# Pairing the mask loads and scan-row stores of two tiles into one DMA in the main edge loop

A Trainium2 kernel in raw Bass, reviewed for correctness before it was run.

## The reference

~~~python
import numpy as np
import jax
import jax.numpy as jnp
def _softmax(x, axis=-1):
    return jax.nn.softmax(x, axis=axis)
def _gelu(x):
    return jax.nn.gelu(x, approximate=True)
def _silu(x):
    return jax.nn.silu(x)
def _sigmoid(x):
    return jax.nn.sigmoid(x)
def _layernorm(x, axis=-1, eps=1e-05):
    m = jnp.mean(x, axis=axis, keepdims=True)
    v = jnp.var(x, axis=axis, keepdims=True)
    return (x - m) / jnp.sqrt(v + eps)
def _scatter_add(tgt, idx, src, axis=0):
    return tgt.at[idx].add(src)
def _segment_sum(src, seg, n):
    return jax.ops.segment_sum(src, seg, n)
kernel_name = 'mk_gnn_preln_d1_gnn_r8_bfe1f3'
def setup_inputs(seed: int=0):
    np.random.seed(seed)
    _w = jnp.asarray
    def _rec_inputs():
        import jax
        import jax.numpy as jnp
        _gk = jax.random.key(seed)
        x = -0.000202 + 1 * jax.random.normal(jax.random.fold_in(_gk, 1), (6250, 128), jnp.float32)
        src = jax.random.randint(jax.random.fold_in(_gk, 2), (100000,), 0, 6250, jnp.int32)
        dst = jax.random.randint(jax.random.fold_in(_gk, 3), (100000,), 0, 6250, jnp.int32)
        _o = jnp.argsort(dst, stable=True)
        src = src[_o]
        dst = dst[_o]
        edge_attr_64 = 0.000189758 + 1.00013 * jax.random.normal(jax.random.fold_in(_gk, 11), (100000, 64), jnp.float32)
        return (x, src, dst, edge_attr_64)
    x, src, dst, edge_attr_64 = _rec_inputs()
    def _L0_gnn_setup():
        import jax, jax.numpy as jnp
        import numpy as np
        NODE_DIM, EDGE_DIM, OUT_DIM = (128, 64, 128)
        N_NODES, N_EDGES = (6250, 100000)
        key = jax.random.key(seed)
        ks = jax.random.split(key, 12)
        x = jax.random.normal(ks[0], (N_NODES, NODE_DIM), dtype=jnp.float32)
        edge_index = jax.random.randint(ks[1], (2, N_EDGES), 0, N_NODES, dtype=jnp.int64)
        edge_attr = jax.random.normal(ks[2], (N_EDGES, EDGE_DIM), dtype=jnp.float32)
        s = 0.05
        W1 = jax.random.normal(ks[3], (NODE_DIM + EDGE_DIM, OUT_DIM), dtype=jnp.float32) * s
        b1 = jnp.zeros((OUT_DIM,), dtype=jnp.float32)
        W2 = jax.random.normal(ks[4], (OUT_DIM, OUT_DIM), dtype=jnp.float32) * s
        b2 = jnp.zeros((OUT_DIM,), dtype=jnp.float32)
        Wm = jax.random.normal(ks[5], (OUT_DIM, OUT_DIM), dtype=jnp.float32) * s
        bm = jnp.zeros((OUT_DIM,), dtype=jnp.float32)
        Wx = jax.random.normal(ks[6], (OUT_DIM, OUT_DIM), dtype=jnp.float32) * s
        bx = jnp.zeros((OUT_DIM,), dtype=jnp.float32)
        Ws = jax.random.normal(ks[7], (OUT_DIM, OUT_DIM), dtype=jnp.float32) * s
        bs = jnp.zeros((OUT_DIM,), dtype=jnp.float32)
        return {'x': x, 'edge_index': edge_index, 'edge_attr': edge_attr, 'W1': W1, 'b1': b1, 'W2': W2, 'b2': b2, 'Wm': Wm, 'bm': bm, 'Wx': Wx, 'bx': bx, 'Ws': Ws, 'bs': bs}
    _L0_gnn_all = _L0_gnn_setup()
    _L0_gnn_in = {k: v for k, v in _L0_gnn_all.items() if k in ('W1', 'b1', 'W2', 'b2', 'Wm', 'bm', 'Wx', 'bx', 'Ws', 'bs')}
    del _L0_gnn_all
    return {'x': x, 'src': src, 'dst': dst, 'edge_attr_64': edge_attr_64, 'L0_gnn_W1': _L0_gnn_in['W1'], 'L0_gnn_b1': _L0_gnn_in['b1'], 'L0_gnn_W2': _L0_gnn_in['W2'], 'L0_gnn_b2': _L0_gnn_in['b2'], 'L0_gnn_Wm': _L0_gnn_in['Wm'], 'L0_gnn_bm': _L0_gnn_in['bm'], 'L0_gnn_Wx': _L0_gnn_in['Wx'], 'L0_gnn_bx': _L0_gnn_in['bx'], 'L0_gnn_Ws': _L0_gnn_in['Ws'], 'L0_gnn_bs': _L0_gnn_in['bs']}
def reference(x, src, dst, edge_attr_64, L0_gnn_W1, L0_gnn_b1, L0_gnn_W2, L0_gnn_b2, L0_gnn_Wm, L0_gnn_bm, L0_gnn_Wx, L0_gnn_bx, L0_gnn_Ws, L0_gnn_bs):
    import jax
    import jax.numpy as jnp
    def _L0_gnn_ref(x, edge_index, edge_attr, W1, b1, W2, b2, Wm, bm, Wx, bx, Ws, bs):
        import jax, jax.numpy as jnp
        import numpy as np
        NODE_DIM, EDGE_DIM, OUT_DIM = (128, 64, 128)
        N_NODES, N_EDGES = (6250, 100000)
        num_nodes = x.shape[0]
        src, dst = (edge_index[0], edge_index[1])
        combined = jnp.concatenate([x[dst], edge_attr], axis=-1)
        messages = jax.nn.relu(combined @ W1 + b1) @ W2 + b2
        agg_sum = jax.ops.segment_sum(messages, dst, num_segments=num_nodes)
        count = jax.ops.segment_sum(jnp.ones((messages.shape[0],), dtype=messages.dtype), dst, num_segments=num_nodes)
        agg_mean = agg_sum / jnp.maximum(count, 1.0)[:, None]
        agg_max = jax.ops.segment_max(messages, dst, num_segments=num_nodes)
        agg_max = jnp.where(jnp.isneginf(agg_max), 0.0, agg_max)
        out = agg_mean @ Wm + bm + (agg_max @ Wx + bx) + (agg_sum @ Ws + bs)
        return out
    edge_index = jnp.stack([src, dst])
    h = jnp.maximum(_layernorm(x, axis=-1), 0.0)
    x = x + _L0_gnn_ref(h, edge_index, edge_attr_64, L0_gnn_W1, L0_gnn_b1, L0_gnn_W2, L0_gnn_b2, L0_gnn_Wm, L0_gnn_bm, L0_gnn_Wx, L0_gnn_bx, L0_gnn_Ws, L0_gnn_bs)
    return x
_drawn_inputs = setup_inputs
def setup_inputs(seed=0):
    import zlib
    import numpy as np
    out = dict(_drawn_inputs(seed))
    spreads = {'L0_gnn_b1': (0.0, 0.1),
     'L0_gnn_b2': (0.0, 0.1),
     'L0_gnn_bm': (0.0, 0.1),
     'L0_gnn_bx': (0.0, 0.1),
     'L0_gnn_bs': (0.0, 0.1)}
    factors = {}
    for name, (base, spread) in spreads.items():
        noise = np.random.default_rng([zlib.crc32(name.encode()), seed]).standard_normal(out[name].shape)
        drawn = base * np.exp(spread * noise) if base else spread * noise
        out[name] = jnp.asarray(drawn.astype(out[name].dtype))
    for name, factor in factors.items():
        out[name] = (out[name] * factor).astype(out[name].dtype)
    return out
~~~

## The kernel before

This version passed the check below.

Parts that the change does not touch are left out, as marked.

~~~python
from contextlib import ExitStack
import concourse.bass as bass
from concourse import mybir
F32 = mybir.dt.float32
BF16 = mybir.dt.bfloat16
I32 = mybir.dt.int32
ALU = mybir.AluOpType
ACT = mybir.ActivationFunctionType
AX = mybir.AxisListType
P = 128
BIG = 1e30
EPS = 1e-5
def at_least(engine, semaphore, value, alone=False):
    if isinstance(value, int) and value <= 0:
        return
    engine.wait_ge(semaphore, value)
    if alone:
        engine.nop(nofuse=True)
U = 4
def rolled(engine, n, order):
    least, most = min(o for _, o in order), max(o for _, o in order)
    first = -(least // U) * U + U
# ... lines 23 to 36 left out
def gnn_kernel(nc, x, dst, edge, W1, b1, W2, b2, Wm, bm, Wx, bx, Ws, bs, out):
    N, F = x.shape
    E, FE = edge.shape
    assert F == P and 2 * FE == P
    L = 4
    NPP = -(-N // P)
    FULL = N // NPP
    REST = N - FULL * NPP
    EVEN = FULL // 16 * 16
    CHUNKS = E // L
    T = -(-(CHUNKS + NPP * P) // P)
    PREP = T // U
    BS = 250
    NB = E // BS
    assert FULL == P - 1 and E % BS == 0 and E % L == 0 and T <= 256 and NPP <= PREP
    utab = nc.dram_tensor("utab", (NPP * P, F), F32, kind="Internal").ap()
    rtab = nc.dram_tensor("rtab", (T * P, 2 * F), F32, kind="Internal").ap()
    mtab = nc.dram_tensor("mtab", (T, 2 * P), BF16, kind="Internal").ap()
    chunk_rows = edge.rearrange("(c l) f -> c (l f)", l=L)
    search_rows = dst.rearrange("(a b) -> a b", b=BS)
    def node_rows(a):
        whole = a[0:FULL * NPP, :].rearrange("(p b) f -> p b f", b=NPP)
        return ((0, EVEN, NPP, whole[0:EVEN]), (EVEN, FULL, NPP, whole[EVEN:FULL]),
                (FULL, FULL + 1, REST, a[FULL * NPP:N, :].rearrange("(p b) f -> p b f", b=REST)))
    with ExitStack() as ctx:
        def sb(name, shape, dt=F32):
            return ctx.enter_context(nc.sbuf_tensor(name, shape, dt))
        def sem(name):
            return ctx.enter_context(nc.semaphore(name))
        bank = [ctx.enter_context(nc.psum_tensor(f"bank{i}", [P, 512], F32)) for i in range(8)]
# ... lines 67 to 139 left out
        def ring(name, shape, dt=F32):
            return stage.enter_context(nc.sbuf_tensor(name, shape, dt))
# ... lines 142 to 203 left out
        HALF = (NPP + 1) // 2
        X_DMAS, W_DMAS = 3, 13
        TILE_GROUPS = ((0, P), (P, T - P))
        ps_uv = bank[0:4]
        with nc.Block() as block:
            @block.sync
            def _(sp):
# ... lines 211 to 221 left out
                for t, a in ((b1r[:, :], b1), (bor[:, 0, :], bm), (bor[:, 1, :], bx), (bor[:, 2, :], bs)):
                    sp.dma_start(t, a.rearrange("(a f) -> a f", a=1).broadcast_to([P, F])).then_inc(w_in, 16)
                sp.dma_start(w1b[0:FE, 0, :], W1[F:F + FE, :]).then_inc(w_in, 16)
                sp.dma_start(w1b[FE:P, 1, :], W1[F:F + FE, :]).then_inc(w_in, 16)
                sp.wait_ge(u_read, NPP)
                sp.dma_start(utab.rearrange("(p b) f -> p b f", b=NPP), us[:, :, :]).then_inc(utab_out, 16)
                for g, (t0, n) in enumerate(TILE_GROUPS):
                    sp.wait_ge(mrows_done, g + 1)
                    sp.dma_start(mtab[t0:t0 + n, :], mrows[0:n, g, :]).then_inc(mtab_out, 16)
                sp.wait_ge(utab_out, 16)
                sp.wait_ge(mtab_out, 32)
            @block.scalar
            def _(act):
                act.wait_ge(lasts_done, 1)
                def add_signs(i, k):
                    j = U * i + k
                    b = bass.ds(j + HALF, 1)
                    at_least(act, signs_step, j - 1)
                    nc.scalar.activation(junk2[:, k, :], lasts[:, :], ACT.Sign, bias=half_less_node[:, b],
# ... lines 241 to 252 left out
                def normalise(i, k):
                    b = U * i + k
                    at_least(act, h_turned, b - U + 1)
                    nc.scalar.activation(hn[:, k, :], xs[:, bass.ds(b, 1), :], ACT.Relu, scale=rstd[:, bass.ds(b, 1)],
                                         bias=shift[:, bass.ds(b, 1)]).then_inc(h_done, 1)
                def take_h(i, k):
                    b = U * i + k
# ... lines 260 to 262 left out
                def take_v(i, k):
                    b = U * i + k
                    at_least(act, u_read, b + 1)
                    nc.scalar.activation(vs[:, bass.ds(b, 1), :], ps_uv[k][:, F:2 * F], ACT.Copy).then_inc(v_read, 1)
                rolled(act, NPP, [(take_h, 1), (normalise, 3), (take_v, -2)])
                act.wait_ge(lane_done, 1)
                def lane_distance(i, k):
                    b = U * i + k
                    at_least(act, lane_hot_done, b - U + 1)
                    nc.scalar.activation(distance[:, k, :], iotab[:, 0:P], ACT.Abs,
                                         bias=less_lane[:, bass.ds(b, 1)]).then_inc(distance_done, 1)
                def last_lane_hot(i, k):
                    b = U * i + k
# ... lines 276 to 284 left out
            def _(pool):
# ... lines 286 to 308 left out
                def find_block(i, k):
                    b = U * i + k
                    if not (isinstance(i, int) and i == 0):
                        pool.wait_ge(found_in[k], 16 * i)
                    pool.indirect_dma_start(
# ... lines 314 to 319 left out
            def _(pe):
# ... lines 321 to 331 left out
                pe.wait_ge(w2o_done, 1)
                b1_rows, b2_rows = (b12[:, o:o + 1].broadcast_to([P, P]) for o in range(2))
                nc.tensor.matmul(ps_r[:, 0:F], w_turned[:, 1, :], w2o[:, 2, :], start=True, stop=True)
                nc.tensor.matmul(ps_r[:, F:2 * F], b1_rows, w2o[:, 2, :], start=True, stop=False)
# ... lines 336 to 354 left out
                def add_nodes(i, k):
                    b = U * i + k
                    at_least(pe, tile_hot_done, b + 1)
                    at_least(pe, lane_hot_done, b + 1)
                    is_int = isinstance(b, int)
                    for j, marks in enumerate((ps_mask, ps_z[0])):
                        last = nc.tensor.matmul(marks[:, 0:T], lane_hot[:, k, j, :], tile_hot[:, k, j, :],
                                                start=is_int and b == 0, stop=is_int and b == NPP - 1)
                    last.then_inc(hot_used, 1)
                rolled(pe, NPP, [(add_nodes, 0)])
# ... lines 365 to 377 left out
            def _(dve):
# ... lines 379 to 387 left out
                def count_blocks(i, k):
                    b = U * i + k
                    at_least(dve, coarse_step, b - 1)
                    v.tensor_scalar(junk[:, k, :], lasts[:, :], nodef[:, bass.ds(b, 1)], 0.0, ALU.is_lt, ALU.add,
                                    accum_out=coarse[:, bass.ds(b, 1)]).then_inc(coarse_step, 1)
                rolled(dve, HALF, [(count_blocks, 0)])
                dve.wait_ge(signs_step, NPP + 1 - HALF)
                v.tensor_scalar(coarse[:, HALF:NPP + 1], signs[:, HALF:NPP + 1], -0.5, NB / 2, ALU.mult,
                                ALU.add).then_inc(coarse_step, 1)
                dve.wait_ge(coarse_step, HALF + 1)
                link(dve, v.tensor_scalar(coarse[:, :], coarse[:, :], float(NB - 1), None, ALU.min))
                v.tensor_copy(coarse_i[:, :], coarse[:, :]).then_inc(coarse_done, 1)
                dve.wait_ge(x_in, 16 * X_DMAS)
                def row_stats(i, k):
                    b = bass.ds(U * i + k, 1)
                    v.bn_stats(stats[:, b, :], xs[:, b, :]).then_inc(stats_done, 1)
                rolled(dve, NPP, [(row_stats, 0)])
# ... lines 405 to 413 left out
                link(dve, v.tensor_scalar(sd[:, 3, :], sd[:, 2, :], 0.5, None, ALU.mult))
                link(dve, v.reciprocal(rstd[:, :], sd[:, 3, :]))
                link(dve, v.tensor_tensor(shift[:, :], mv[:, :, 0], rstd[:, :], ALU.mult))
                v.tensor_scalar(shift[:, :], shift[:, :], -1.0, None, ALU.mult).then_inc(rstd_done, 1)
                v.tensor_copy(row[:, :], row_i[:, :])
                dve.wait_ge(const_done, 2)
                v.tensor_copy(iotab[:, :], iota_i[:, :])
                v.tensor_copy(slotf[:, :], sloti[:, :])
                dve.wait_ge(w_in, 16 * W_DMAS)
                link(dve, v.tensor_tensor(bor[:, 0, :], bor[:, 0, :], bor[:, 1, :], ALU.add))
                v.tensor_tensor(bor[:, 0, :], bor[:, 0, :], bor[:, 2, :], ALU.add)
                def add_b1(i, k):
                    at_least(dve, uv_done, U * i + k + 1)
                    v.tensor_tensor(us[:, bass.ds(U * i + k, 1), :], ps_uv[k][:, 0:F], b1r[:, :],
                                    ALU.add).then_inc(u_read, 1)
                def count_edges(i, k):
                    b = U * i + k
                    dve.wait_ge(found_in[k], 16 * i + 16)
                    at_least(dve, fine_step, b - 1)
                    v.tensor_scalar(junk[:, k, 0:BS], found[:, bass.ds(b, 1), :], nodef[:, bass.ds(b, 1)], 0.0,
                                    ALU.is_lt, ALU.add, accum_out=fine[:, bass.ds(b, 1)]).then_inc(fine_step, 1)
                rolled(dve, NPP, [(count_edges, 0), (add_b1, 0)])
                count_edges(NPP // U, NPP % U)
                dve.wait_ge(fine_step, NPP + 1)
                link(dve, v.scalar_tensor_tensor(start[:, :], coarse[:, :], float(BS), fine[:, :], ALU.mult,
                                                 ALU.add))
                first, end = start[:, 0:NPP], start[:, 1:NPP + 1]
                v.tensor_copy(edge_i[:, 0, :], first)
                link(dve, v.scalar_tensor_tensor(edge_f[:, 1, :], end, -1.0, first, ALU.add, ALU.max))
                link(dve, v.tensor_copy(edge_i[:, 1, :], edge_f[:, 1, :]))
                v.tensor_scalar(chunk_i[:, :, :], edge_i[:, :, :], (L - 1).bit_length(), None,
                                ALU.logical_shift_right)
                v.tensor_scalar(place_i[:, :, :], edge_i[:, :, :], L - 1, None, ALU.bitwise_and)
                link(dve, v.tensor_tensor(count[:, 0:NPP], end, first, ALU.subtract))
                v.tensor_copy(place_f[:, :, :], place_i[:, :, :])
                v.tensor_scalar(rcount[:, :], count[:, 0:NPP], 1.0, None, ALU.max)
                v.tensor_scalar(some[:, 0:NPP], count[:, 0:NPP], 0.0, None, ALU.is_gt)
                link(dve, v.tensor_copy(chunk_f[:, :, :], chunk_i[:, :, :]))
                for j in range(2):
                    last = v.tensor_tensor(slot_f[:, j, :], chunk_f[:, j, :], nodef[:, 0:NPP], ALU.add)
                link(dve, last)
                v.tensor_scalar(mark[:, 0, :], place_f[:, 0, :], 1.0, None, ALU.add)
                link(dve, v.tensor_copy(slot_i[:, :, :], slot_f[:, :, :]))
                v.tensor_scalar(tile_i[:, :, :], slot_i[:, :, :], 7, None, ALU.logical_shift_right)
                v.tensor_scalar(lane_i[:, :, :], slot_i[:, :, :], P - 1, None, ALU.bitwise_and)
                link(dve, v.tensor_tensor(mark[:, 1, :], place_f[:, 1, :], some[:, 0:NPP], ALU.add))
                v.tensor_scalar(mark[:, 1, :], mark[:, 1, :], -1.0, float(L), ALU.mult, ALU.add)
                v.tensor_copy(tile_f[:, :, :], tile_i[:, :, :])
                v.tensor_scalar(less_lane[:, :], lane_i[:, 1, :], -1.0, None, ALU.mult).then_inc(lane_done, 1)
                v.tensor_copy(lane_f[:, :, :], lane_i[:, :, :]).then_inc(lane_done, 1)
                dve.wait_ge(lane_done, 2)
                def tile_hots(i, k):
                    b = bass.ds(U * i + k, 1)
                    at_least(dve, hot_used, U * i + k - U + 1)
                    v.tensor_scalar(lane_hot[:, k, 0, :], iotab[:, 0:P], lane_f[:, 0, b], None, ALU.is_equal)
                    for j in range(2):
                        last = v.tensor_scalar(tile_hot[:, k, j, :], iotab[:, 0:T], tile_f[:, j, b], mark[:, j, b],
                                               ALU.is_equal, ALU.mult)
                    last.then_inc(tile_hot_done, 1)
                rolled(dve, NPP, [(tile_hots, 0)])
                v.reciprocal(rcount[:, :], rcount[:, :])
                link(dve, v.tensor_tensor(slots_l[:, :], slot_f[:, 1, :], slot_f[:, 0, :], ALU.subtract))
                link(dve, v.tensor_scalar(slots_l[:, :], slots_l[:, :], 1.0, float(L), ALU.add, ALU.mult))
                v.tensor_tensor(others[:, :], slots_l[:, :], count[:, 0:NPP], ALU.subtract)
                dve.wait_ge(hot_used, NPP)
                v.tensor_scalar(starts[:, :], ps_mask[:, 0:T], 0.0, None, ALU.is_gt).then_inc(starts_done, 1)
                v.tensor_scalar(before[:, :], ps_mask[:, 0:T], -1.0, 0.0, ALU.add, ALU.max)
                v.tensor_copy(after[:, :], ps_z[0][:, 0:T])
                dve.wait_ge(starts_done, 1)
                v.tensor_scalar(goes_on[:, :], starts[:, :], -1.0, 1.0, ALU.mult, ALU.add).then_inc(goes_on_done, 1)
                dve.wait_ge(prefix_done, 1)
                link(dve, v.tensor_copy(total[:, :], ps_r[:, 256:256 + T]))
                link(dve, v.tensor_tensor_scan(out=upto[:, :], data0=total[:, :], data1=zeros[:, :],
                                               initial=-1.0, op0=ALU.add, op1=ALU.add))
                link(dve, v.tensor_tensor(upto[:, :], upto[:, :], total[:, :], ALU.subtract))
                link(dve, v.tensor_tensor(s_node[:, :], upto[:, :], ps_r[:, 0:T], ALU.add))
                v.tensor_scalar(base[0:1, :], s_node[0:1, :], float(NPP * P - P), None, ALU.min).then_inc(base_done, 1)
                link(dve, v.tensor_tensor(upto[:, :], slotf[:, :], s_node[:, :], ALU.subtract))
                v.tensor_scalar(s_index[:, :], upto[:, :], float(CHUNKS - 1), None, ALU.min)
                v.tensor_copy(base_i[:, :], base[:, :])
                for l in range(L):
                    last = v.tensor_scalar(late[:, :, l], after[:, :], float(L - 1 - l), None, ALU.is_gt)
                link(dve, last)
                for l in range(L):
                    last = v.scalar_tensor_tensor(inv[:, :, l], before[:, :], float(l), late[:, :, l], ALU.is_gt,
                                                  ALU.add)
                dve.wait_ge(base_bc, 1)
                link(dve, last)
                v.tensor_tensor(s_rel[:, :], s_node[:, :], ps_z[1][:, 0:T], ALU.subtract)
                v.tensor_scalar(own[:, :, :], inv[:, :, :], -1.0, 1.0, ALU.mult, ALU.add)
        stage.close()
        idx = ring("idx", [P, U, 1], I32)
        ea = ring("ea", [P, U, L * FE])
        uw = ring("uw", [P, U, F])
        sel = ring("sel", [P, U, P])
        eaT = ring("eaT", [P, U, L // 2, P])
        nuT = ring("nuT", [P, U, P])
        rp = ring("rp", [P, U, L, P])
        half = ring("half", [P, U, 2, P])
        rsum = ring("rsum", [P, U, P])
        mred = ring("mred", [P, U, P])
        smax = ring("smax", [P, U, P])
        ssum = ring("ssum", [P, U, P])
        rT = ring("rT", [P, U, 2 * P])
        masks = ring("masks", [P, U, 2, P], BF16)
        masks_in = [sem(f"masks_in{k}") for k in range(U)]
        ea_in = [sem(f"ea_in{k}") for k in range(U)]
        uw_in = [sem(f"uw_in{k}") for k in range(U)]
        rows_out = [sem(f"rows_out{k}") for k in range(U)]
        idx_done = sem("idx_done")
        ea_done = sem("ea_done")
        turned = sem("turned")
        eaT_done = sem("eaT_done")
        z_done = sem("z_done")
        rp_done = sem("rp_done")
        half_done = sem("half_done")
        rsum_done = sem("rsum_done")
        m_done = sem("m_done")
        spread_done = sem("spread_done")
        sel_done = sem("sel_done")
        mred_done = sem("mred_done")
        scan_done = sem("scan_done")
        prepared = sem("prepared")
        r_turned = sem("r_turned")
        rT_done = sem("rT_done")
        AHEAD = 3
        with nc.Block() as block:
            @block.gpsimd
            def _(pool):
                def take_index(i, k):
                    t = U * i + k
                    if not (isinstance(i, int) and i == 0):
                        pool.wait_ge(ea_in[k], 16 * i)
                    nc.gpsimd.tensor_copy(idx[:, k, :], s_index[:, bass.ds(t, 1)]).then_inc(idx_done, 1)
                def gather(i, k):
                    t = U * i + k
                    at_least(pool, idx_done, t + 1)
                    at_least(pool, turned, t - U + 1, alone=True)
                    pool.indirect_dma_start(
                        out=ea[:, k, :], out_offset=None, in_=chunk_rows,
                        in_offset=bass.IndirectOffsetOnAxis(ap=idx[:, k, :], axis=0)
                    ).then_inc(ea_in[k], 16)
                def sum_edges(i, k):
                    t = U * i + k
                    at_least(pool, rp_done, t + 1)
                    nc.gpsimd.tensor_tensor(half[:, k, :, :], rp[:, k, 0:2, :], rp[:, k, 2:4, :],
                                            ALU.add).then_inc(half_done, 1)
                    at_least(pool, half_done, t + 1)
                    at_least(pool, scan_done, t - U + 1)
                    nc.gpsimd.tensor_tensor(rsum[:, k, :], half[:, k, 0, :], half[:, k, 1, :],
                                            ALU.add).then_inc(rsum_done, 1)
                rolled(pool, T, [(take_index, 4), (sum_edges, 0), (gather, 4)])
            @block.tensor
            def _(pe):
                def spread(i, k):
                    t = U * i + k
                    at_least(pe, sel_done, t)
                    nc.tensor.matmul(ps_mask[:, 0:P], s_rel[:, bass.ds(t, 1)].broadcast_to([P, P]),
                                     identb[:, :], start=True, stop=True).then_inc(spread_done, 1)
                def turn(i, k):
                    t = U * i + k
                    at_least(pe, ea_done, t + 1)
                    pe.wait_ge(uw_in[k], 16 * i + 16)
                    at_least(pe, sel_done, t + 1)
                    at_least(pe, eaT_done, t - 1)
                    nc.tensor.transpose(ps_t[k % 2][:, 0:P], ea[:, k, 0:P], ident[:, :])
                    nc.tensor.transpose(ps_t[k % 2][:, P:2 * P], ea[:, k, P:2 * P], ident[:, :])
                    nc.tensor.matmul(ps_t[k % 2][:, 2 * P:3 * P], uw[:, k, :], sel[:, k, :], start=True,
                                     stop=True).then_inc(turned, 1)
                def edge_product(i, k):
                    t = U * i + k
                    at_least(pe, eaT_done, t + 1)
                    at_least(pe, rp_done, t - 1)
                    z = ps_z[k % 2].rearrange("f (j r s) -> f j r s", j=L // 2, r=2)
                    for r in range(2):
                        last = nc.tensor.matmul(z[:, :, r, :], w1b[:, r, :], eaT[:, k, :, :], start=True, stop=True)
                    last.then_inc(z_done, 1)
                def message(i, k):
                    t = U * i + k
                    at_least(pe, rp_done, t + 1)
                    at_least(pe, mred_done, t - 1)
                    nc.tensor.matmul(ps_m[k % 2][:, :], w2[:, :], rp[:, k, :, :], start=True, stop=False,
                                     skip_group_check=True)
                    for l in range(L):
                        last = nc.tensor.matmul(ps_m[k % 2][:, l * P:(l + 1) * P],
                                                inv[:, bass.ds(t, 1), l].broadcast_to([P, P]),
                                                neg_ident[:, :], start=False, stop=l == L - 1,
                                                skip_group_check=True)
                    last.then_inc(m_done, 1)
                def turn_scans(i, k):
                    t = U * i + k
                    at_least(pe, scan_done, t + 1)
                    at_least(pe, rT_done, t)
                    nc.tensor.transpose(ps_r[:, 0:P], smax[:, k, :], ident[:, :])
                    nc.tensor.transpose(ps_r[:, P:2 * P], ssum[:, k, :], ident[:, :]).then_inc(r_turned, 1)
                rolled(pe, T, [(spread, AHEAD), (turn, 1), (edge_product, 0), (message, -1),
                               (turn_scans, -3)])
            @block.scalar
            def _(act):
                def zero_others(i, k):
                    t = U * i + k
                    act.wait_ge(ea_in[k], 16 * i + 16)
                    for l in range(L):
                        last = nc.scalar.activation(ea[:, k, l * FE:(l + 1) * FE], ea[:, k, l * FE:(l + 1) * FE],
                                                    ACT.Copy, scale=own[:, bass.ds(t, 1), l])
                    last.then_inc(ea_done, 1)
                def take_turned(i, k):
                    t = U * i + k
                    at_least(act, turned, t + 1)
                    at_least(act, z_done, t - U + 1)
                    at_least(act, rp_done, t - U + 1)
                    nc.scalar.activation(eaT[:, k, :, :], ps_t[k % 2][:, 0:2 * P], ACT.Copy)
                    nc.scalar.activation(nuT[:, k, :], ps_t[k % 2][:, 2 * P:3 * P], ACT.Copy,
                                         scale=-1.0).then_inc(eaT_done, 1)
                def take_rows(i, k):
                    t = U * i + k
                    at_least(act, r_turned, t + 1)
                    at_least(act, rows_out[k], 16 * i)
                    nc.scalar.activation(rT[:, k, :], ps_r[:, 0:2 * P], ACT.Copy).then_inc(rT_done, 1)
                rolled(act, T, [(take_turned, 1), (zero_others, 2), (take_rows, -3)])
            @block.sync
            def _(sp):
                def load_u(i, k):
                    t = U * i + k
                    at_least(sp, turned, t - U + 1)
                    first = sp.value_load(base_i[0:1, bass.ds(t, 1)], min_val=0, max_val=NPP * P - P)
                    sp.dma_start(uw[:, k, :], utab[bass.ds(first, P), :]).then_inc(uw_in[k], 16)
                def load_masks(i, k):
                    t = U * i + k
                    at_least(sp, scan_done, t - U + 1)
                    sp.dma_start(masks[:, k, :, :],
                                 mtab[bass.ds(t, 1), :].broadcast_to([P, 2 * P])).then_inc(masks_in[k], 16)
                def store(i, k):
                    t = U * i + k
                    at_least(sp, rT_done, t + 1)
                    sp.dma_start(rtab[bass.ds(t * P, P), :], rT[:, k, :]).then_inc(rows_out[k], 16)
                rolled(sp, T, [(load_u, 3), (load_masks, 1), (store, -3)])
                for k in range(U):
                    sp.wait_ge(rows_out[k], 16 * ((T - k + U - 1) // U))
            @block.vector
            def _(dve):
                v = nc.vector
                def select_nodes(i, k):
                    t = U * i + k
                    at_least(dve, spread_done, t + 1)
                    at_least(dve, turned, t - U + 1)
                    v.tensor_scalar(sel[:, k, :], ps_mask[:, 0:P], row[:, :], None,
                                    ALU.is_equal).then_inc(sel_done, 1)
                def relu_less_u(i, k):
                    t = U * i + k
                    at_least(dve, z_done, t + 1)
                    at_least(dve, m_done, t - U + 1)
                    at_least(dve, rsum_done, t - U + 1)
                    v.tensor_tensor(rp[:, k, :, :], ps_z[k % 2].rearrange("f (l s) -> f l s", l=L),
                                    nuT[:, k:k + 1, :].broadcast_to([P, L, P]), ALU.max).then_inc(rp_done, 1)
                def reduce_message(i, k):
                    t = U * i + k
                    at_least(dve, m_done, t + 1)
                    at_least(dve, scan_done, t - U + 1)
                    v.tensor_reduce(mred[:, k, :], ps_m[k % 2].rearrange("f (l s) -> f s l", l=L), AX.X,
                                    ALU.max).then_inc(mred_done, 1)
                def scan(i, k):
                    t = U * i + k
                    at_least(dve, rsum_done, t + 1)
                    dve.wait_ge(masks_in[k], 16 * i + 16)
                    at_least(dve, mred_done, t + 1)
                    at_least(dve, scan_done, t)
                    at_least(dve, r_turned, t - U + 1)
                    first, before = isinstance(t, int) and t == 0, (k - 1) % U
                    v.tensor_tensor_scan(out=ssum[:, k, :], data0=masks[:, k, 1, :], data1=rsum[:, k, :],
                                         initial=0.0 if first else ssum[:, before, P - 1:P], op0=ALU.mult,
                                         op1=ALU.add)
                    v.tensor_tensor_scan(out=smax[:, k, :], data0=masks[:, k, 0, :], data1=mred[:, k, :],
                                         initial=-BIG if first else smax[:, before, P - 1:P], op0=ALU.add,
                                         op1=ALU.max).then_inc(scan_done, 1)
                def prepare(i, k):
                    if isinstance(i, int) and i >= PREP or k == 0:
                        return
                    b = bass.ds(i, 1)
                    at_least(dve, prepared, 3 * i + k - 1)
                    if k == 1:
                        v.tensor_tensor(xs[:, b, :], xs[:, b, :], bor[:, 0:1, :], ALU.add).then_inc(prepared, 1)
                    elif k == 2:
                        v.scalar_tensor_tensor(xs[:, b, :], vs[:, b, :], some[:, b], xs[:, b, :], ALU.mult,
                                               ALU.add).then_inc(prepared, 1)
                    else:
                        v.scalar_tensor_tensor(xs[:, b, :], bv[:, 1:2, :], count[:, b], xs[:, b, :], ALU.mult,
                                               ALU.add).then_inc(prepared, 1)
                rolled(dve, T, [(select_nodes, AHEAD), (scan, -2), (relu_less_u, 0), (reduce_message, -1),
                                (prepare, 0)])
        stage.close()
        rg = ring("rg", [P, NPP, 2 * F])
        ru = ring("ru", [P, U, F])
        sm = ring("sm", [P, U, 2, F])
        smT = ring("smT", [P, U, 2, P])
        ob = ring("ob", [P, U, F])
        rg_in = [sem(f"rg_in{k}") for k in range(U)]
        ru_done = sem("ru_done")
        max_done = sem("max_done")
        sum_mid = sem("sum_mid")
        sum_done = sem("sum_done")
        sm_turned = sem("sm_turned")
        smT_done = sem("smT_done")
        o_done = sem("o_done")
        o_mid = sem("o_mid")
        o_ready = sem("o_ready")
        out_out = sem("out_out")
        ps_s, ps_o = bank[0:2], bank[2:4]
        with nc.Block() as block:
            @block.gpsimd
            def _(pool):
                for b in range(NPP):
                    if b >= U:
                        pool.wait_ge(rg_in[b % U], 16 * (b // U))
                    pool.indirect_dma_start(
                        out=rg[:, b, :], out_offset=None, in_=rtab,
                        in_offset=bass.IndirectOffsetOnAxis(ap=slot_i[:, 1, b:b + 1], axis=0)
                    ).then_inc(rg_in[b % U], 16)
            @block.scalar
            def _(act):
                def others_relu(i, k):
                    b = U * i + k
                    at_least(act, sum_done, b - U + 1)
                    nc.scalar.activation(ru[:, k, :], us[:, bass.ds(b, 1), :], ACT.Relu,
                                         scale=others[:, bass.ds(b, 1)]).then_inc(ru_done, 1)
                def drop_empty(i, k):
                    b = U * i + k
                    act.wait_ge(rg_in[k], 16 * i + 16)
                    at_least(act, sm_turned, b - U + 1)
                    nc.scalar.activation(sm[:, k, 1, :], rg[:, bass.ds(b, 1), 0:F], ACT.Copy,
                                         scale=some[:, bass.ds(b, 1)]).then_inc(max_done, 1)
                def take_turned(i, k):
                    b = U * i + k
                    at_least(act, sm_turned, b + 1)
                    at_least(act, o_done, b - U + 1)
                    nc.scalar.activation(smT[:, k, :, :], ps_s[k % 2][:, 0:2 * P], ACT.Copy).then_inc(smT_done, 1)
                rolled(act, NPP, [(others_relu, 2), (drop_empty, 1), (take_turned, 0)])
            @block.tensor
            def _(pe):
                def turn(i, k):
                    b = U * i + k
                    at_least(pe, sum_done, b + 1)
                    at_least(pe, max_done, b + 1)
                    at_least(pe, smT_done, b - 1)
                    nc.tensor.transpose(ps_s[k % 2][:, 0:P], sm[:, k, 0, :], ident[:, :])
                    nc.tensor.transpose(ps_s[k % 2][:, P:2 * P], sm[:, k, 1, :], ident[:, :]).then_inc(sm_turned, 1)
                def outputs(i, k):
                    b = U * i + k
                    at_least(pe, smT_done, b + 1)
                    at_least(pe, o_ready, b - 1)
                    nc.tensor.matmul(ps_o[k % 2][:, 0:2 * F], smT[:, k, 0, :], w2o[:, 0:2, :], start=True, stop=False,
                                     skip_group_check=True)
                    nc.tensor.matmul(ps_o[k % 2][:, 0:F], smT[:, k, 1, :], wo[:, 2, :], start=False, stop=True,
                                     skip_group_check=True).then_inc(o_done, 1)
                rolled(pe, NPP, [(turn, 1), (outputs, 0)])
            @block.vector
            def _(dve):
                v = nc.vector
                def sum_relu(i, k):
                    b = U * i + k
                    dve.wait_ge(rg_in[k], 16 * i + 16)
                    at_least(dve, sm_turned, b - U + 1)
                    v.scalar_tensor_tensor(sm[:, k, 0, :], us[:, bass.ds(b, 1), :], slots_l[:, bass.ds(b, 1)],
                                           rg[:, bass.ds(b, 1), F:2 * F], ALU.mult, ALU.add).then_inc(sum_mid, 1)
                def less_others(i, k):
                    b = U * i + k
                    at_least(dve, sum_mid, b + 1)
                    at_least(dve, ru_done, b + 1)
                    v.tensor_tensor(sm[:, k, 0, :], sm[:, k, 0, :], ru[:, k, :], ALU.subtract).then_inc(sum_done, 1)
                def add_mean(i, k):
                    b = U * i + k
                    at_least(dve, o_done, b + 1)
                    v.scalar_tensor_tensor(ob[:, k, :], ps_o[k % 2][:, F:2 * F], rcount[:, bass.ds(b, 1)],
                                           xs[:, bass.ds(b, 1), :], ALU.mult, ALU.add).then_inc(o_mid, 1)
                def add_rest(i, k):
                    b = U * i + k
                    at_least(dve, o_mid, b + 1)
                    v.tensor_tensor(xs[:, bass.ds(b, 1), :], ob[:, k, :], ps_o[k % 2][:, 0:F],
                                    ALU.add).then_inc(o_ready, 1)
                rolled(dve, NPP, [(sum_relu, 2), (add_mean, -1), (less_others, 2), (add_rest, -1)])
# ... lines 794 to 803 left out
_INS = ["x", "dst", "edge_attr_64", "L0_gnn_W1", "L0_gnn_b1", "L0_gnn_W2", "L0_gnn_b2", "L0_gnn_Wm", "L0_gnn_bm",
        "L0_gnn_Wx", "L0_gnn_bx", "L0_gnn_Ws", "L0_gnn_bs"]
def kernel(**inputs):
# ... lines 807 to 811 left out
    for name in _INS:
        a = np.ascontiguousarray(inputs[name])
        arrays[f"in_{name}"] = a
        args.append(nc.dram_tensor(f"in_{name}", a.shape, mybir.dt.from_np(a.dtype), kind="ExternalInput").ap())
    args.append(nc.dram_tensor("out_0", inputs["x"].shape, F32, kind="ExternalOutput").ap())
    gnn_kernel(nc, *args)
    r = run_bass_kernel_spmd(nc, [arrays], core_ids=[0])
    return r.results[0]["out_0"]
~~~

## The change

The main loop issued one mask load and one row store per 128-slot tile from the sync queue. This version moves two neighbouring tiles with each DMA: `load_masks` fetches two rows of `mtab` on even tiles, and `store` writes two tiles of `rT` to `rtab` on odd tiles, with a single-tile form for the odd last tile. The four semaphores of each ring become two, one per pair of slots; the waits in `take_rows` and `scan` index them with `k // 2`, and the final drain loops over them with `h`. The aim is to halve the fixed cost and issue time of these transfers.

~~~diff
--- before.py
+++ after.py
@@ -515,12 +515,12 @@
         smax = ring("smax", [P, U, P])
         ssum = ring("ssum", [P, U, P])
         rT = ring("rT", [P, U, 2 * P])
         masks = ring("masks", [P, U, 2, P], BF16)
-        masks_in = [sem(f"masks_in{k}") for k in range(U)]
+        masks_in = [sem(f"masks_in{k}") for k in range(U // 2)]
         ea_in = [sem(f"ea_in{k}") for k in range(U)]
         uw_in = [sem(f"uw_in{k}") for k in range(U)]
-        rows_out = [sem(f"rows_out{k}") for k in range(U)]
+        rows_out = [sem(f"rows_out{k}") for k in range(U // 2)]
         idx_done = sem("idx_done")
         ea_done = sem("ea_done")
         turned = sem("turned")
         eaT_done = sem("eaT_done")
@@ -627,9 +627,9 @@
                                          scale=-1.0).then_inc(eaT_done, 1)
                 def take_rows(i, k):
                     t = U * i + k
                     at_least(act, r_turned, t + 1)
-                    at_least(act, rows_out[k], 16 * i)
+                    at_least(act, rows_out[k // 2], 16 * i)
                     nc.scalar.activation(rT[:, k, :], ps_r[:, 0:2 * P], ACT.Copy).then_inc(rT_done, 1)
                 rolled(act, T, [(take_turned, 1), (zero_others, 2), (take_rows, -3)])
             @block.sync
             def _(sp):
@@ -638,19 +638,28 @@
                     at_least(sp, turned, t - U + 1)
                     first = sp.value_load(base_i[0:1, bass.ds(t, 1)], min_val=0, max_val=NPP * P - P)
                     sp.dma_start(uw[:, k, :], utab[bass.ds(first, P), :]).then_inc(uw_in[k], 16)
                 def load_masks(i, k):
-                    t = U * i + k
-                    at_least(sp, scan_done, t - U + 1)
-                    sp.dma_start(masks[:, k, :, :],
-                                 mtab[bass.ds(t, 1), :].broadcast_to([P, 2 * P])).then_inc(masks_in[k], 16)
+                    if k % 2:
+                        return
+                    t = U * i + k
+                    n = min(2, T - t) if isinstance(t, int) else 2
+                    at_least(sp, scan_done, t + n - U)
+                    sp.dma_start(masks[:, k:k + n, :, :],
+                                 mtab[bass.ds(t, n), :].rearrange("(a t) f -> a t f", a=1).broadcast_to([P, n, 2 * P])
+                                 ).then_inc(masks_in[k // 2], 16)
                 def store(i, k):
                     t = U * i + k
+                    alone = isinstance(t, int) and t == T - 1 and k % 2 == 0
+                    if k % 2 == 0 and not alone:
+                        return
+                    n = 1 if alone else 2
                     at_least(sp, rT_done, t + 1)
-                    sp.dma_start(rtab[bass.ds(t * P, P), :], rT[:, k, :]).then_inc(rows_out[k], 16)
+                    sp.dma_start(rtab[bass.ds((t + 1 - n) * P, n * P), :].rearrange("(t p) f -> p t f", p=P),
+                                 rT[:, k + 1 - n:k + 1, :]).then_inc(rows_out[k // 2], 16)
                 rolled(sp, T, [(load_u, 3), (load_masks, 1), (store, -3)])
-                for k in range(U):
-                    sp.wait_ge(rows_out[k], 16 * ((T - k + U - 1) // U))
+                for h in range(U // 2):
+                    sp.wait_ge(rows_out[h], 16 * ((T - 2 * h + U - 1) // U))
             @block.vector
             def _(dve):
                 v = nc.vector
                 def select_nodes(i, k):
@@ -674,9 +683,9 @@
                                     ALU.max).then_inc(mred_done, 1)
                 def scan(i, k):
                     t = U * i + k
                     at_least(dve, rsum_done, t + 1)
-                    dve.wait_ge(masks_in[k], 16 * i + 16)
+                    dve.wait_ge(masks_in[k // 2], 16 * i + 16)
                     at_least(dve, mred_done, t + 1)
                     at_least(dve, scan_done, t)
                     at_least(dve, r_turned, t - U + 1)
                     first, before = isinstance(t, int) and t == 0, (k - 1) % U
~~~

## The check

The check is the build for the chip, then a run in the instruction-level simulator with its race detector on. The run must end, and the outputs must be finite and agree with the reference within bounds. The ways it can end:

A. it passes
B. a data race: two accesses to the same memory (SBUF, PSUM or DRAM) that nothing orders, a PSUM bank conflict among them
C. a semaphore race: a wait that different increments can meet, or an increment or clear that is not ordered with a wait and can change what the wait sees
D. deadlock or hang: instructions wait on each other for ever, whether the build finds the cycle, the simulator stops, or the run times out
E. NaN or inf turns up in an output or on the way
F. wrong values: finite, but they differ from the reference by more than the check allows
G. a read of memory that was never written or still holds another tile's data, or an access out of bounds
H. the build refuses the kernel: no space, an operand or instruction that the hardware rules do not allow, or a check of the builder such as low-precision accumulation
I. the chip stops the program with an error

## The review, before the run

The sizes are NPP = 49, CHUNKS = 25000 and T = ceil(31272 / 128) = 245 = 4·61 + 1. The last tile is t = 244, with i = 61 and k = 0, so it has no partner. The body of `rolled` is not shown. It is taken to run the same steps as before, with integer tiles at both ends.

**`masks` slots.**
- The load for (t, t+1) waits `at_least(sp, scan_done, t + n - U)`, which is scan_done >= t-2. Scans through t-3 are then finished, so both slots (last read by t-4 and t-3) are free.
- The lone load at 244 has n = 1 and waits for 241, so scan 240 is done. It writes slot 0 only.

**`masks_in` counts.**
- Semaphore 0 gets 61 pair loads plus the lone one, and scan 244 waits for 16·62. Semaphore 1 gets 61, and scan 243 waits for 16·61. Both match.
- The Trainium skill's "DMA: Bandwidth & Descriptors" warns that two DMAs in flight on one semaphore can satisfy a wait early. That cannot happen here. The next load on a semaphore needs a scan that already waited for the previous load's full count.
- The lone load can raise semaphore 0 before scan 241 reaches its wait for 976. The vector engine already saw 976 in scan 240, so that wait has only one meaning.

**`rT` slots and `rows_out`.**
- `take_rows` waits `rows_out[k // 2]` >= 16·i, which is i finished stores of that half. Store i-1 read this slot.
- Store i is issued after rT_done >= t+1 for the odd tile. That covers both tiles, because scalar increments arrive in order.
- Both takes of pair i waited for store i-1, so the stores on one semaphore are serial.
- Tile 244 waits for 16·61, which the store of (240, 241) supplies.
- Final drain: h = 0 gives 248 // 4 = 62 and h = 1 gives 246 // 4 = 61. These equal the stores issued.

**Deadlock.** This is the place that deserves the least trust, because a mask wait now comes one sync step earlier.
- At sync step t-1, with t even, the queue has issued `load_u(t+2)` and waits for scan t-3, which is in vector step t-1.
- That scan sits behind `select_nodes(t+2)`, which needs `spread(t+2)` and so tensor step t-2 complete. `turn(t-1)` in that step needs `load_u(t-1)` from sync step t-4.
- Scan t-3 needs its masks, loaded at sync step t-5, and rsum from pool step t-3.
- `turn_scans(t-5)` needs `take_rows(t-6)`, which needs the store of (t-10, t-9) at sync step t-6.
- In general `take_rows(t)` with t even, in scalar step t+3, needs the store at sync step t. That store needs `take_rows(t-3)` from scalar step t.
- Every dependency points to an earlier sync step, so no cycle closes.

**Addresses and layout.**
- The store covers rows (t-1)·128 to (t+1)·128, viewed `"(t p) f -> p t f"`, against `rT[:, k-1:k+1, :]`. Tile t-1 is in the lower slot, so the order agrees.
- The lone store covers 244·128 to 245·128 from slot 0, which is in bounds.
- The mask source is [128, n, 256] with a zero step on partitions, and the destination is [128, n, 2, 128]. The old DMA also paired a flat row with a split one.
- Partitions stay in dim 0 on the SBUF side.
- `bass.ds(t, 2)` is used only where a partner exists. `load_u` at offset 3 keeps the last tiles out of the rolled loop, so `n` and `alone` see integers at 244.

**Build.** `rearrange` after a runtime `bass.ds` is new in the visible code. It reshapes static dims over a runtime offset, and `broadcast_to` already follows such slices. SBUF size is unchanged and four fewer semaphores are used.

**Other.** `rtab` is complete before the next block gathers it, because the drain waits on both halves. Arithmetic, dtypes and PSUM use are untouched.

Chances: A 0.90, B 0.02, C 0.02, D 0.02, E 0.005, F 0.01, G 0.005, H 0.015, I 0.005.

Forecast: A

## The result

The version passed the check.

## Which parts matter

Each of these was run through the same check:

- the change without its part at lines 519 to 522 (from `masks_in = [sem(f"masks_in{k}") for k in range(U)]`) of the kernel before: passed the check
- the change without its part at lines 642 to 652 (from `t = U * i + k`) of the kernel before: was refused by the build ("IndexError: list index out of range /   line 650, in _: rolled(sp, T, [(load_u, 3), (load_masks, 1), (store, -3)]) /   line 30, in rolled: at(t)")
- the change without its part at lines 678 to 678 (from `dve.wait_ge(masks_in[k], 16 * i + 16)`) of the kernel before: was refused by the build ("IndexError: list index out of range /   line 711, in _: rolled(dve, T, [(select_nodes, AHEAD), (scan, -2), (relu_less_u, 0), (reduce_message, -1), /   line 30, in rolled: at(t)")

## Why

The version passed the whole check. With T = 245 = 4·61 + 1, it makes 122 pair transfers and one lone transfer in each direction.

**Reuse of the `masks` slots.** The sync queue writes the slots and `scan` reads them.
- A pair load for tiles t and t+1 overwrites what scans t-4 and t-3 read.
- It waits `at_least(sp, scan_done, t + n - U)`. With n = 2 that is t-2, so scan t-3 is finished.
- Keeping the old `t - U + 1` would have covered only scan t-4. The second slot could then be overwritten while scan t-3 reads it (not run).

**One semaphore for two tiles.** Scans t and t+1 both wait for 16·i + 16 on `masks_in[k // 2]`.
- The next pair load on that semaphore, for t+4, waits for scan_done >= t+2. Both waits have passed by then, and no two pair loads share the semaphore in flight.
- The lone load at 244 waits only for 241, so it may raise semaphore 0 before scan 241 reaches its wait for 976. Scan 240, earlier on the same engine, already waited for 976. The lone load writes slot 0, and scan 241 reads slot 1.

**Stores and reuse of `rT`.** The odd tile's store waits `at_least(sp, rT_done, t + 1)`. This count covers the even tile too, because both increments come in order from the scalar engine.
- A store issued on the even tile with that same wait could have read a slot not yet filled for this lap (not run).
- `take_rows` waits for i stores on `rows_out[k // 2]`, and store i-1 is the one that read its slot.
- The drain waits for 248 // 4 = 62 and 246 // 4 = 61 stores. Those are the numbers issued, counting the lone one on semaphore 0.

**Progress.** In sync code order, step t-1 (t even) issues `load_u(t+2)`, then meets the mask wait for scan t-3. Its `store` call is for tile t-4, which is even, so no store is issued in that step.
- The masks of scan t-3 were loaded at sync step t-5, before the wait.
- The tensor work that must finish before vector step t-1 needs `take_rows(t-6)`. That needs the store of (t-10, t-9) at sync step t-6, again earlier.
- So along these links the queue does not wait for something it would itself issue later. The run ended, which agrees.

**Odd tail and addresses.** At t = 244, `min(2, T - t)` gives one row and `alone` gives one tile.
- A pair load there would have reached row 245 of `mtab`, whose last row is 244. Skipping the store would have left the last rows of `rtab` unwritten (neither was run).
- Both forms need an integer t at 244. Most of `rolled` is left out, so this is inferred from the pass. The visible line `first = -(least // U) * U + U` does not show how the loop ends.
- `"(t p) f -> p t f"` puts tile t-1 in the lower slot, which matches `rT[:, k + 1 - n:k + 1, :]`.

**Runs with a part left out.**
- Without the shorter semaphore lists the kernel still passes. Only indices 0 and 1 are used, so the list length is tidiness.
- Without the new sync code, or without the new index in `scan`, the build stops with `IndexError: list index out of range`. The old code asks for `masks_in[k]` beyond a two-entry list.
- These refusals show that the indices must change together. They say nothing about whether the new wait values are tight.

**Not settled.** No run weakens `t + n - U`, the store's wait, the wait in `take_rows` or the drain counts. That each is needed rests on reading the code.

## On a chip

The skill page "DMA: Bandwidth & Descriptors" says that a DMA's semaphore is raised separately for each engine, and that two DMAs in flight on one semaphore can meet a wait early. The code keeps the pair transfers on one semaphore serial, and the lone load, which can raise its semaphore before scan 241 reaches its wait, is issued after scan 240 saw the full count that wait asks for. No chip run is shown, so whether fewer and larger transfers save time there is open.

## The review in hindsight

The forecast was right. The deciding steps were the counts, above all "which is scan_done >= t-2. Scans through t-3 are then finished", together with the drain's 62 and 61 and the separate treatment of the lone load against scan 241.

The deadlock part named the real new risk, a mask wait one sync step earlier. It followed the wait through the vector and tensor steps back to earlier sync steps. Its closing line, "Every dependency points to an earlier sync step", is wider than the links it lists, but the listed links include those that return to the sync queue.

One statement was firmer than the visible code allows. "`load_u` at offset 3 keeps the last tiles out of the rolled loop" depends on lines of `rolled` that are left out, although the review did say that its body was assumed. The doubt about `rearrange` after a runtime `bass.ds` was rightly kept small, and the build accepted it.

## What to carry to other kernels

When one DMA takes over the work of two, recompute the reuse wait for the last slot it writes, and the data wait for the last slot it reads. When two slots share a DMA semaphore, show that every wait for one value has passed before the next increment can start, or, as at the lone load here, that the full count for that value was already waited for before the next DMA is issued, since the skill's DMA page warns that overlapping DMAs on one semaphore can meet a wait early. Work out the odd tail by itself: its size, its semaphore value and its share of the final drain. Change every index into a shortened semaphore list together; two runs that left old indices behind were refused at build.
